# A change to a kernel

A Trainium2 kernel in raw Bass. Each change is traced through the code before it is run; then its result is given, and at the end why.

## The inputs

From the reference program:

~~~python
kernel_name = 'mk_adj_ffn_d1_adj_r2_7227b1'
~~~

The reference program's inputs, by name, type and shape:

~~~text
x: float32 [1354, 256]
adj: float32 [1354, 1354]
L0_gnn_Wq: float32 [256, 256]
L0_gnn_bq: float32 [256]
L0_gnn_Wk: float32 [256, 256]
L0_gnn_bk: float32 [256]
L0_gnn_Wv: float32 [256, 256]
L0_gnn_bv: float32 [256]
L0_ffn_router_w: float32 [256, 8]
L0_ffn_router_b: float32 [8]
L0_ffn_w1: float32 [8, 256, 512]
L0_ffn_b1: float32 [8, 512]
L0_ffn_wg: float32 [8, 512, 512]
L0_ffn_bg: float32 [8, 512]
L0_ffn_wv: float32 [8, 512, 512]
L0_ffn_bv: float32 [8, 512]
L0_ffn_w2: float32 [8, 512, 256]
L0_ffn_b2: float32 [8, 256]
~~~

## The kernel

This version passes the check below. Parts that the changes do not touch are left out, as marked.

~~~python
from contextlib import ExitStack
import concourse.bass as bass
from concourse import mybir
P = 128
ALU = mybir.AluOpType
ACT = mybir.ActivationFunctionType
AX_X = mybir.AxisListType.X
F32 = mybir.dt.float32
F32R = mybir.dt.float32r
BF16 = mybir.dt.bfloat16
I32 = mybir.dt.int32
U32 = mybir.dt.uint32
EPS = 1e-5
# ... lines 14 to 19 left out
def wait_apart(eng, passed, *waits):
    for sem, value in waits:
        wait(eng, sem, value)
    if any(not isinstance(value, int) for _, value in waits):
        eng.sem_inc(passed)
def pipeline(eng, step, first, last, total):
    for s in range(first):
        step(s)
    with eng.Fori(first, last) as s:
        step(s)
    for s in range(last, total):
        step(s)
def attention_then_top2_experts(
    nc, x, adj, Wq, bq, Wk, bk, Wv, bv, router_w, router_b, w1, b1, wg, bg, wv, bvv, w2, b2, out
):
    N, D = x.shape
    E, _, H = w1.shape
    TOPK = 2
    TILES = -(-N // P)
    LAST = N - (TILES - 1) * P
    KD, KH = D // P, H // P
    REGION = TILES * P + P
    BLOCKS = (TOPK * N + E - 1 + E * (P - 1)) // P
    MATS = 2 * E
# ... lines 44 to 49 left out
    W2_SIZE = KH * D
# ... lines 51 to 55 left out
    B_SLOTS = 3
    ROWS = 4
    VW = D + 2
# ... lines 59 to 65 stand in the diff
    def span(t, n):
        return slice(t * P, t * P + n)
    with ExitStack() as ctx:
        def sem(name):
            return ctx.enter_context(nc.semaphore(name))
# ... lines 71 to 87 left out
        x1 = keep.place("x1", [P, TILES, D])
        xn2_all_at = keep.at
        xn2_all = keep.place("xn2_all", [P, TILES, D])
# ... lines 91 to 103 left out
        b1rows = keep.place("b1rows", [E * KH, P])
        b1T = keep.place("b1T", [P, E * KH])
# ... lines 106 to 119 left out
        mv = keep.place("mv", [P, TILES, 2])
        rs = keep.place("rs", [P, 6, TILES])
# ... lines 122 to 132 left out
        count = keep.place("count", [P, 8, E])
# ... lines 134 to 143 left out
        bqk = keep.place("bqk", [P, 2, KD])
# ... lines 145 to 196 left out
        wqk = [before_probs.place(f"wqk_{s}", [P, KD, D], F32R) for s in ("hi", "lo")]
# ... lines 198 to 205 left out
        after = Area(att_at, keep.at)
# ... lines 207 to 211 left out
        bT = [[moe.place(f"bT{i}_{s}", [P, KD, P], F32R) for s in ("hi", "lo")] for i in range(2)]
# ... lines 213 to 215 left out
        gT = [[moe.place(f"gT{i}_{s}", [P, KH, P], F32R) for s in ("hi", "lo")] for i in range(2)]
        picked = moe.place("picked", [P, TILES, TOPK, D])
        ps = ctx.enter_context(nc.psum_tensor("ps", [P, 8, BANK], F32))
# ... lines 219 to 233 left out
        x_in = [sem(f"x_in{g}") for g in range(len(GROUPS))]
        wv_in, wqk_in, bq_in = sem("wv_in"), sem("wqk_in"), sem("bq_in")
        small_in, adj_in = sem("small_in"), sem("adj_in")
        bias_in, b1_in = sem("bias_in"), sem("b1_in")
        cleared = sem("cleared")
# ... lines 239 to 245 stand in the diff
        b1T_mm, row_done = sem("b1T_mm"), sem("row_done")
        bv_added = sem("bv_added")
        v_mm, v_hi, v_lo = sem("v_mm"), sem("v_hi"), sem("v_lo")
# ... lines 249 to 281 left out
        gathered = [[sem(f"gathered{t}_{k}") for k in range(TOPK)] for t in range(TILES)]
        part_added, added, result_out = sem("part_added"), sem("added"), sem("result_out")
        pool_passed, ys_cleared = sem("pool_passed"), sem("ys_cleared")
        def r32(ap):
            return ap.bitcast(F32)
        def experts_of(engine, s):
            return nc.values_load_multi_w_load_instructions(
                step_experts[0:1, s + 2, :], engines=[engine], min_val=0, max_val=E - 1)[1]
        NEWTON2 = 7
        ROUTED = 7
        def newton(wait_ge, engine, t, n):
            var, y, tmp = ln2[:n, 0:1], ln2[:n, 1:2], ln2[:n, 2:3]
            wait_ge(rough_done, t + 1)
            engine.tensor_scalar(var, var, -0.5, None, ALU.mult).then_inc(newton2, 1)
            for i in range(3):
                wait_ge(newton2, NEWTON2 * t + 2 * i + 1)
# ... lines 298 to 323 stand in the diff
        @block.sync
        def _(sp):
            def load_small(dst, src):
# ... lines 327 to 329 left out
            def load_adj(t):
                n = width(t)
# ... lines 332 to 341 left out
            def load_first_row(j):
                if j > 0:
                    sp.wait_ge(acc_done, KH * (j - 1) + 1)
                else:
                    sp.wait_ge(consts, 3)
                sp.dma_start(first_row[0:1, :], (bg, bvv)[j % 2][j // 2:j // 2 + 1, :]).then_inc(first_row_in, 16)
# ... lines 348 to 351 left out
            def store_product(i):
                e, c = i // 4, i % 4 * H
                sp.wait_ge(prod_done, i + 1)
                if e == 0:
                    sp.dma_start(first_products[:, AT_LO + c:AT_LO + c + H], r32(ring_lo[:, i % 2, :])
                                 ).then_inc(prod_out[i % 2], 16)
                    sp.dma_start(first_products[:, AT_HI + c:AT_HI + c + H], r32(ring_hi[:, i % 2, :])
# ... lines 359 to 361 left out
            for g, (t0, n) in enumerate(GROUPS):
                whole = n if t0 + n < TILES else n - 1
                sp.dma_start(x1[:, t0:t0 + whole, :],
                             x[t0 * P:(t0 + whole) * P, :].rearrange("(t p) d -> p t d", p=P)
# ... lines 366 to 371 stand in the diff
            load_small(bv_row[:, :], bv.rearrange("(a n) -> a n", a=1).broadcast_to([P, D]))
            load_small(rb[:, :], router_b.rearrange("(a n) -> a n", a=1).broadcast_to([P, E]))
            load_small(rw[:, :, :], router_w.rearrange("(k p) e -> p k e", p=P))
# ... lines 375 to 380 left out
            load_first_row(1)
            store_product(0)
            load_first_row(2)
# ... lines 384 to 388 left out
            def load_weights(e):
                if e == 0:
                    for r in range(2):
                        sp.wait_ge(prod_out[r], 64)
                    sp.dma_start(r32(weights[:, 0, 0:2 * C_SIZE]), first_products).then_inc(prod_in[0], 16)
# ... lines 394 to 415 left out
            for s in range(TILES + 1):
                j = s + 1
                if s == 0:
                    load_first_row(3)
                store_bias_row(j)
                store_product(2 * j)
                if 0 < s and s + 1 < TILES:
                    sp.wait_ge(logits_done, s + 1)
# ... lines 424 to 434 stand in the diff
                                 zeros[:, :].rearrange("p (a d) -> p a d", a=1)
                                 .broadcast_to([P, (part.stop - part.start) // P, D])).then_inc(ys_cleared, 16)
# ... lines 437 to 462 left out
            store_product(2 * MATS - 2)
            store_bias_row(MATS - 1)
            load_bias(2)
            store_product(2 * MATS - 1)
# ... lines 467 to 474 left out
            for t in range(TILES):
                n = width(t)
                sp.wait_ge(added, t + 1)
                sp.dma_start(out[span(t, n), :], x1[:n, t, :]).then_inc(result_out, 16)
# ... lines 479 to 481 left out
        def _(pool):
            G = nc.gpsimd
            G.memset(ident[:, :], 0.0).then_inc(zeros_set, 1)
            G.memset(tri[:, :], 1.0).then_inc(zeros_set, 1)
            G.memset(ones[:, :], 1.0).then_inc(zeros_set, 1)
            G.memset(ones_f[:, :], 1.0).then_inc(consts, 1)
            G.memset(zeros[:, :], 0.0).then_inc(consts, 1)
            G.memset(first_row[:, :], 0.0).then_inc(consts, 1)
            pool.wait_ge(zeros_set, 3)
            G.affine_select(out=ident[:, :], in_=ident[:, :], compare_op=ALU.not_equal, fill=1.0,
                            base=0, pattern=[[-1, P]], channel_multiplier=1).then_inc(consts, 1)
            G.affine_select(out=tri[:, :], in_=tri[:, :], compare_op=ALU.is_gt, fill=0.0,
                            base=0, pattern=[[1, P]], channel_multiplier=-1).then_inc(consts, 1)
            G.tensor_copy(ones_r[:, :], ones[:, :]).then_inc(consts, 1)
            G.iota(iota8[:, :], pattern=[[1, E]], base=0, channel_multiplier=0,
                   allow_small_or_imprecise_dtypes=True).then_inc(consts, 1)
            G.iota(region_base[:, :], pattern=[[REGION, E]], base=0, channel_multiplier=0,
                   allow_small_or_imprecise_dtypes=True).then_inc(consts, 1)
            G.iota(thresholds[:, :, :], pattern=[[0, E], [P, TILES]], base=0, channel_multiplier=0,
                   allow_small_or_imprecise_dtypes=True).then_inc(consts, 1)
            G.iota(block_no[:, :], pattern=[[1, 32]], base=0, channel_multiplier=0,
                   allow_small_or_imprecise_dtypes=True).then_inc(consts, 1)
            G.memset(up_to[:, :, :], 1.0).then_inc(zeros_set, 1)
            G.memset(tiles_to[:, :, :], 1.0).then_inc(zeros_set, 1)
            pool.wait_ge(zeros_set, 5)
            G.affine_select(out=tiles_to[:, :, :], in_=tiles_to[:, :, :], compare_op=ALU.is_ge, fill=0.0,
                            base=0, pattern=[[1, TILES], [-1, TILES]], channel_multiplier=0
                            ).then_inc(consts, 1)
            G.affine_select(out=up_to[:, :, :], in_=up_to[:, :, :], compare_op=ALU.is_ge, fill=0.0,
# ... lines 511 to 517 stand in the diff
                                ALU.subtract).then_inc(m_lo, 1)
            def sum_lo(j):
                pool.wait_ge(acc_hi_done, j + 1)
                G.tensor_tensor(acc_lo[j % ACCS][:, :], acc[j % ACCS][:, :], r32(acc_hi[j % 2][:, :]),
                                ALU.subtract).then_inc(acc_lo_done, 1)
            def matrix_lo(j):
                pool.wait_ge(m_hi, j + 1)
                pool.wait_ge(acc_done, KH * (j + 1))
                for k in range(KH):
                    chunk_lo(j, k)
            def count_tile(t):
                pool.wait_ge(rank_mm, t + 1)
                pool.wait_ge(counted_done, t + 1)
                G.tensor_tensor(counted[:width(t), :], counted[:width(t), :], chosen[:width(t), t % 2, :], ALU.add
                                ).then_inc(counted_done, 1)
            def scatter(t):
                n = width(t)
                pool.wait_ge(rows_cleared, 16 * (t + 1))
                pool.wait_ge(posi_done, t + 1)
                for k in range(TOPK):
# ... lines 538 to 544 stand in the diff
                chunk_lo(0, k)
            sum_lo(0)
            for j in (1, 2):
# ... lines 548 to 554 left out
            for s in range(1, TILES + 1):
                if 0 <= s - 2:
                    newton(pool.wait_ge, G, s - 2, P)
# ... lines 558 to 565 left out
            pool.wait_ge(m_hi, MATS)
            pool.wait_ge(acc_done, KH * (MATS - 1) + 2)
            for k in range(2):
                chunk_lo(MATS - 1, k)
# ... lines 570 to 572 left out
            def product_lo(e):
                if e == 0:
                    pool.wait_ge(prod_in[0], 16)
                    pool.sem_inc(prod_lo)
                    return
                if e >= SLOTS:
                    pool.wait_ge(prod_in[e % SLOTS], 16 * (e // SLOTS + 1))
                    G.tensor_copy(weights[:, e % SLOTS, AT_HI:AT_HI + C_SIZE],
                                  landed[:, e % SLOTS, AT_LO:AT_LO + C_SIZE]).then_inc(prod_hi, 1)
                pool.wait_ge(prod_hi, e)
                G.tensor_tensor(weights[:, e % SLOTS, AT_LO:AT_LO + C_SIZE],
                                landed[:, e % SLOTS, AT_LO:AT_LO + C_SIZE],
                                r32(weights[:, e % SLOTS, AT_HI:AT_HI + C_SIZE]), ALU.subtract).then_inc(prod_lo, 1)
            def down_lo(e):
                if e >= SLOTS:
                    pool.wait_ge(w2_in[e % SLOTS], 16 * (e // SLOTS + 1))
                    G.tensor_copy(weights[:, e % SLOTS, AT_HI2:AT_HI2 + W2_SIZE],
                                  landed[:, e % SLOTS, AT_LO2:AT_LO2 + W2_SIZE]).then_inc(w2_hi, 1)
                pool.wait_ge(w2_hi, e + 1)
                G.tensor_tensor(weights[:, e % SLOTS, AT_LO2:AT_LO2 + W2_SIZE],
                                landed[:, e % SLOTS, AT_LO2:AT_LO2 + W2_SIZE],
                                r32(weights[:, e % SLOTS, AT_HI2:AT_HI2 + W2_SIZE]), ALU.subtract).then_inc(w2_lo, 1)
# ... lines 595 to 600 left out
            def add_first(t):
# ... lines 602 to 606 left out
                G.tensor_tensor(x1[:n, t, :], x1[:n, t, :], picked[:n, t, 0, :], ALU.add).then_inc(part_added, 1)
            for k in range(TOPK):
                for t in range(TILES):
# ... lines 610 to 613 left out
                    n = width(t)
                    done = pool.value_load(needs[0:1, k, t:t + 1], min_val=1, max_val=BLOCKS)
                    pool.wait_ge(y_out, 16 * done)
                    pool.sem_inc(pool_passed)
# ... lines 618 to 622 left out
        def _(act):
# ... lines 624 to 627 left out
            def q_part(t):
                n = width(t)
# ... lines 630 to 636 left out
            def sum_hi(j):
                act.wait_ge(acc_done, KH * (j + 1))
                if j >= 2:
                    act.wait_ge(bias_mm, j - 1)
                copy(acc_hi[j % 2][:, :], acc[j % ACCS][:, :]).then_inc(acc_hi_done, 1)
            def w1_hi(e, r, bank):
                act.wait_ge(w1T_mm, 2 * e + r + 1)
                if e >= 2:
                    act.wait_ge(prod_mm, 4 * (e - 1))
                copy(w1T[e % 2][0][:, 2 * r:2 * r + 2, :], by_k(ps[:, bank, :], 2)).then_inc(w1T_hi, 1)
# ... lines 647 to 656 left out
                    copy(ring_hi[:, i % 2, :], ps[:, bank_of(i), :]).then_inc(first_hi, 1)
                else:
                    copy(ring[:, i % 2, :], ps[:, bank_of(i), :]).then_inc(prod_done, 1)
# ... lines 660 to 671 stand in the diff
                w = width(t)
                act.wait_ge(xnT_done, t + 1)
                copy(xT[0][:, :, span(t, w)], by_k(ps[:, t % 2, 0:D], KD)[:, :, 0:w]).then_inc(xT_hi, 1)
            def v_part(t):
                w = width(t)
                act.wait_ge(v_mm, t + 1)
                copy(v[:w, t, 0, :], ps[:w, 2 + t % 2, 0:D]).then_inc(v_hi, 1)
            def keep_q(g):
                t0, n = GROUPS[g]
                cols = slice(t0 * P, min(N, (t0 + n) * P))
                act.wait_ge(small_done, 3)
                for m in range(KD):
                    act.wait_ge(q_mm, KD * g + m + 1)
                    nc.scalar.activation(qT[:, m, cols], ps[:, 6 + m, 0:cols.stop - cols.start], ACT.Identity,
# ... lines 686 to 710 stand in the diff
                    act.wait_ge(q_sum, KD)
                    q_part(0)
                if t == 6:
                    matrix_hi(1)
                    keep_product(0)
                if t == 7:
                    sum_hi(0)
# ... lines 718 to 720 left out
                if t == 9:
                    sum_hi(1)
            keep_q(2)
            def xn2T_part(t):
                n = width(t)
# ... lines 726 to 728 left out
            def pT_part(t, c):
                n = width(t)
                k0, kn = GROUPS[c]
                act.wait_ge(pT_mm, len(GROUPS) * t + c + 1)
# ... lines 733 to 748 left out
            def probabilities(t):
                n = width(t)
# ... lines 751 to 754 left out
            def tiles(s):
                j = s + 1
                if 0 <= s - 3:
# ... lines 758 to 771 stand in the diff
                    probabilities(s)
                else:
                    xn2T_part(TILES - 2)
# ... lines 775 to 780 left out
            w1_hi(1, 0, SPARE)
            w1_hi(1, 1, MISC)
            sum_hi(2)
# ... lines 784 to 789 left out
            matrix_hi(MATS - 1)
            xn2T_part(TILES - 1)
            keep_bias_row(LATE, MIX)
            w1_hi(LATE // 2 + 1, LATE % 2, COMB)
            keep_product(2 * LATE)
            sum_hi(MATS - 1)
# ... lines 796 to 816 left out
            keep_product(2 * MATS - 2)
# ... lines 818 to 820 left out
            def experts(s):
# ... lines 822 to 836 left out
                if 0 <= s - 1 < BLOCKS:
# ... lines 838 to 840 left out
                    copy(gT[(s - 1) % 2][0][:, :, :], by_k(ps[:, BANK_GT[(s - 1) % 2], :], KH)).then_inc(gT_hi, 1)
# ... lines 842 to 848 left out
        def _(pe):
# ... lines 850 to 863 left out
            pe.wait_ge(wqk_in, 48)
# ... lines 865 to 871 left out
            def turn_biases():
# ... lines 873 to 876 left out
                for m in range(KD):
                    for k in range(KD):
                        last = nc.tensor.matmul(ps[:, 7, TURNED + m:TURNED + m + 1], wk_raw[:, k, m * P:(m + 1) * P],
                                                bqk[:, 0, k:k + 1], start=k == 0, stop=k == KD - 1)
# ... lines 881 to 888 stand in the diff
                                               xn2_all[:w, t, k * P:(k + 1) * P], ident[:w, :w])
                last.then_inc(xnT_done, 1)
            def turn_w1(e, r, bank):
                if r == 0:
                    pe.wait_ge(w1_in, 16 * (e + 1))
                for k in range(2):
                    for d in range(KD):
                        last = nc.tensor.transpose(ps[:, bank, k * D + d * P:k * D + (d + 1) * P],
                                                   w1raw[:, d, (2 * r + k) * P:(2 * r + k + 1) * P], ident[:, :])
                last.then_inc(w1T_mm, 1)
# ... lines 899 to 903 left out
            def multiply(j, d, chunks=range(KH)):
                pe.wait_ge(m_lo, KH * j + chunks[-1] + 1)
                pe.wait_ge(w1T_lo, 2 * (j // 2 + 1))
                e = j // 2
                last = product(ps[:, bank_of(2 * j + d), :],
                               [(both(w1T[e % 2], slice(None), k, slice(d * P, (d + 1) * P)),
                                 (hi[j % HIS][:, k, :], lo[j % RAWS][:, k, :])) for k in chunks],
                               begins=0 in chunks, ends=KH - 1 in chunks)
                if KH - 1 in chunks:
                    last.then_inc(prod_mm, 1)
            def value_rows(t):
                w = width(t)
                pe.wait_ge(xT_lo, t + 1)
# ... lines 917 to 923 left out
            def queries(g):
                t0, n = GROUPS[g]
                cols = slice(t0 * P, min(N, (t0 + n) * P))
                for m in range(KD):
                    if g > 0:
                        pe.wait_ge(q_sum, KD * (g - 1) + m + 1)
                    else:
                        pe.wait_ge(small_done, 4)
                        pe.wait_ge(wqk_lo, 1)
                    product(ps[:, 6 + m, 0:cols.stop - cols.start],
                            [(both(wqk, slice(None), k, slice(m * P, (m + 1) * P)),
# ... lines 935 to 938 left out
            for t in range(TILES):
# ... lines 940 to 942 left out
                if t == 0:
                    pe.wait_ge(b1_in, 16)
# ... lines 945 to 957 stand in the diff
                    multiply(0, 1)
            queries(2)
            def scores_of(t):
                n = width(t)
# ... lines 962 to 971 left out
            def turn_probs(t, c):
                n = width(t)
                k0, kn = GROUPS[c]
                pe.wait_ge(exp_done, t + 1)
                if c == 2:
                    pe.wait_ge(pT_lo, len(GROUPS) * t + 1)
                else:
                    wait(pe, pT_lo, len(GROUPS) * t)
# ... lines 980 to 983 left out
                for k in range(k0, k0 + kn):
                    w = width(k)
# ... lines 986 to 988 left out
            def route(t):
                n = width(t)
# ... lines 991 to 999 left out
            def rank(t):
                n = width(t)
# ... lines 1002 to 1006 left out
                else:
                    pe.wait_ge(pT_lo, len(GROUPS) * TILES)
# ... lines 1009 to 1022 left out
            def mix(t):
# ... lines 1024 to 1026 left out
                for k in range(TILES):
                    c = k // PER
                    if k % PER == 0:
                        pe.wait_ge(pT_lo, len(GROUPS) * t + c + 1)
# ... lines 1031 to 1076 left out
            pe.wait_ge(q_sum, KD * len(GROUPS))
# ... lines 1078 to 1134 left out
            def experts(s):
                e_y, e_gu = experts_of(mybir.EngineType.PE, s)
                if 0 <= s < BLOCKS:
# ... lines 1138 to 1141 left out
                    else:
                        pe.wait_ge(prod_done, 2 * MATS - 2 + 2 * s)
# ... lines 1144 to 1146 left out
                if 0 <= s < BLOCKS:
                    if s >= 2:
                        pe.wait_ge(gated_done, s - 1)
                    elif s == 0:
                        pe.wait_ge(prod_done, 2 * MATS)
                    against(ps[:, BANK_U[s % 2], :], bT[s % 2], e_gu, (AT_HI + KD * H, AT_LO + KD * H), H, KD
                            ).then_inc(u_mm, 1)
                if 0 <= s - 1 < BLOCKS:
# ... lines 1155 to 1158 left out
                    else:
                        pe.wait_ge(experts_set, 2)
                        pe.wait_ge(bias_row_done, MATS)
                    for k in range(KH):
# ... lines 1163 to 1165 left out
                if 0 <= s - 2 < BLOCKS:
# ... lines 1167 to 1171 left out
                    against(ps[:, BANK_Y, 0:D], gT[b % 2], e_y, (AT_HI2, AT_LO2), D, KH).then_inc(y_mm, 1)
# ... lines 1173 to 1176 left out
        def _(dve):
            V = nc.vector
            def sub(o, a, b):
                return V.tensor_tensor(o, a, b, ALU.subtract)
            MAGIC = float(0x5f3759df)
            def rough_rsqrt(y, var):
                return V.tensor_scalar(y.bitcast(I32), var.bitcast(I32), -0.5, MAGIC, ALU.mult, ALU.add)
            V.memset(mv[:, :, :], 1.0).then_inc(mv_done, 1)
# ... lines 1185 to 1189 left out
            def statistics(g):
                t0, n = GROUPS[g]
                dve.wait_ge(x_in[g], 16 if t0 + n < TILES else 32)
                for t in range(t0, t0 + n):
                    V.bn_stats(stats[:width(t), t, :], x1[:width(t), t, :]).then_inc(stat_done, 1)
                dve.wait_ge(mv_done, t0 + 1)
                for t in range(t0, t0 + n):
# ... lines 1197 to 1207 stand in the diff
                V.tensor_scalar(row_add[:w, t:t + 1], ps[:w, 2 + t % 2, D:D + 1], bqk_sum[:w, :], SCALE,
                                ALU.add, ALU.mult).then_inc(row_done, 1)
                sub(v[:w, t, 1, :], ps[:w, 2 + t % 2, 0:D], r32(v[:w, t, 0, :])).then_inc(v_lo, 1)
            def x_rest(t):
                w = width(t)
                dve.wait_ge(xT_hi, t + 1)
                sub(xT[1][:, :, span(t, w)], ps[:, t % 2, 0:D].rearrange("p (k n) -> p k n", k=KD)[:, :, 0:w],
                    r32(xT[0][:, :, span(t, w)])).then_inc(xT_lo, 1)
            def q_rest(t):
                n = width(t)
                dve.wait_ge(q_hi, t + 1)
                sub(qs[1][:, :, :n], qT[:, :, span(t, n)], r32(qs[0][:, :, :n])).then_inc(q_lo, 1)
            def gather_bias(j, chunks=range(KH)):
                e, buf = j // 2, raw[j % RAWS]
                for k in chunks:
                    if k > 0:
                        dve.wait_ge(acc_done, KH * j + k)
                    else:
                        dve.wait_ge(raw_in[j % RAWS], 16 * (j // RAWS + 1))
                        dve.wait_ge(first_row_in, 16 * (j + 1))
                        if j >= ACCS:
                            dve.wait_ge(bias_mm, j - ACCS + 1)
                    V.scalar_tensor_tensor(acc[j % ACCS][:, :], buf[:, k, :], b1T[:, e * KH + k:e * KH + k + 1],
                                           first_row[:, :] if k == 0 else acc[j % ACCS][:, :], ALU.mult, ALU.add
                                           ).then_inc(acc_done, 1)
            def w1_rest(e, r, bank):
                dve.wait_ge(w1T_hi, 2 * e + r + 1)
                sub(w1T[e % 2][1][:, 2 * r:2 * r + 2, :], ps[:, bank, :].rearrange("p (k n) -> p k n", k=2),
                    r32(w1T[e % 2][0][:, 2 * r:2 * r + 2, :])).then_inc(w1T_lo, 1)
            def first_rest(i):
                dve.wait_ge(first_hi, i + 1)
# ... lines 1239 to 1248 stand in the diff
            dve.wait_ge(wqk_mm, 1)
            V.tensor_copy(bk_turned[:, :, :], ps[:, 4:7:2, D:VW]).then_inc(small_done, 1)
            dve.wait_ge(bq_in, 16)
            V.tensor_tensor(bqk_each[:, :], bqk[:, 0, :], wk_raw[:, :, D], ALU.mult).then_inc(bqk_mult, 1)
            dve.wait_ge(wvT_hi, 2)
            dve.wait_ge(small_done, 1)
            sub(wvT[1][:, :, D:VW], bk_turned[:, :, :], r32(wvT[0][:, :, D:VW])).then_inc(wvT_lo, 1)
            x_rest(0)
            x_rest(1)
            dve.wait_ge(small_mm, 1)
            V.tensor_copy(bqk_sum[:, :], ps[:, 7, 66:67]).then_inc(small_done, 1)
# ... lines 1260 to 1285 stand in the diff
                if t == 7:
                    gather_bias(1, (1, 2))
                    q_rest(0)
                if t == 8:
                    gather_bias(1, (3,))
                    first_rest(1)
            def pT_rest(t, c):
                n = width(t)
                k0, kn = GROUPS[c]
                dve.wait_ge(pT_hi, len(GROUPS) * t + c + 1)
                for rows, ks, kc in ((P, k0, kn if k0 + kn < TILES else kn - 1),
                                     (LAST, TILES - 1, 1 if k0 + kn == TILES else 0)):
                    if kc:
                        o = sub(pT[1][:rows, ks:ks + kc, :n],
                                ps[:rows, 3 + c % 2, :].rearrange("p (k n) -> p k n", n=P)
                                [:, ks - k0:ks - k0 + kc, 0:n],
                                r32(pT[0][:rows, ks:ks + kc, :n]))
                o.then_inc(pT_lo, 1)
            def normalise2(t):
                n = width(t)
# ... lines 1306 to 1309 left out
                V.tensor_scalar(xn2_all[:n, t, :], x1[:n, t, :], mv2[:n, 0:1], ln2[:n, 1:2],
                                ALU.subtract, ALU.mult).then_inc(xn2_done, 1)
            def choose(t):
                n = width(t)
                dve.wait_ge(router_mm, t + 1)
                V.tensor_tensor(scores_all[:n, t, :], ps[:n, MISC, 256:256 + E], rb[:n, :], ALU.add
# ... lines 1316 to 1334 left out
            def place_tile(t):
# ... lines 1336 to 1343 left out
                V.tensor_tensor(hot_place[:n, :, :], hot_all[:n, t, :, :],
                                place_in[:n, :].rearrange("p (a e) -> p a e", a=1)
                                .broadcast_to([n, TOPK, E]), ALU.mult).then_inc(rank_hot, 1)
                dve.wait_ge(rank_hot, t + 1)
                V.tensor_reduce(pos_all[:n, t, :], hot_place[:n, :, :], AX_X, ALU.add).then_inc(pos_done, 1)
                dve.wait_ge(pos_done, t + 1)
                V.tensor_copy(posi_all[:n, t, :], pos_all[:n, t, :]).then_inc(posi_done, 1)
            def add_mix(t):
                n = width(t)
# ... lines 1353 to 1355 left out
                V.scalar_tensor_tensor(x1[:n, t, :], ps[:n, MIX, 0:D], rowinv[:n, :], x1[:n, t, :],
                                       ALU.mult, ALU.add).then_inc(mix_sum, 1)
                dve.wait_ge(mix_sum, t + 1)
                V.bn_stats(st2[:n, :], x1[:n, t, :]).then_inc(ln2_step, 1)
# ... lines 1360 to 1363 left out
                V.tensor_scalar(ln2[:n, 0:1], mv2[:n, 1:2], EPS, None, ALU.add).then_inc(ln2_step, 1)
                dve.wait_ge(ln2_step, 3 * t + 3)
                rough_rsqrt(ln2[:n, 1:2], ln2[:n, 0:1]).then_inc(rough_done, 1)
            def logits(t):
                n = width(t)
                dve.wait_ge(adj_in, 16 * (t + 1))
                dve.wait_ge(scores_mm, t + 1)
                V.tensor_tensor_reduce(out=probs[:n, :], in0=flat[:n, 0:N], in1=adj_sb[:n, :],
                                       scale=2.0, scalar=-3.0e38, op0=ALU.add, op1=ALU.max,
                                       accum_out=rowmax[:n, :]).then_inc(logits_done, 1)
                dve.wait_ge(logits_done, t + 1)
                V.tensor_scalar(negmax[:n, 0:1], rowmax[:n, :], row_add[:n, t:t + 1], -1.0, ALU.add, ALU.mult
                                ).then_inc(negmax_done, 1)
                dve.wait_ge(negmax_done, 2 * t + 1)
                V.tensor_scalar(negmax[:n, 1:2], negmax[:n, 0:1], row_add[:n, t:t + 1], None, ALU.add
                                ).then_inc(negmax_done, 1)
            def tiles(s):
# ... lines 1381 to 1383 left out
                n = width(s - 1)
                V.reciprocal(rowinv[:n, :], rowsum[:n, :]).then_inc(inv_done, 1)
                if 0 <= s - 3:
# ... lines 1387 to 1392 stand in the diff
                    gather_bias(s + 3, range(KH // 2, KH))
                pT_rest(s - 1, 2)
                if s < TILES:
                    logits(s)
                w1_rest(j // 2 + 1, j % 2, COMB)
# ... lines 1398 to 1401 left out
                if s == TILES:
                    gather_bias(MATS - 1, range(KH // 2))
                add_mix(s - 1)
                if s == TILES - 1:
                    gather_bias(MATS - 2, range(KH // 2))
            def last_rest(chunks):
                for k in chunks:
                    sub(lo[(MATS - 1) % RAWS][:, k, :], raw[(MATS - 1) % RAWS][:, k, :],
                        r32(hi[(MATS - 1) % HIS][:, k, :])).then_inc(m_lo, 1)
            dve.wait_ge(consts, 12)
            dve.wait_ge(row_done, TILES)
            gather_bias(2)
            logits(0)
            first_rest(2)
            w1_rest(1, 0, SPARE)
# ... lines 1417 to 1423 stand in the diff
            newton(dve.wait_ge, V, TILES - 1, LAST)
            normalise2(TILES - 1)
            choose(TILES - 2)
            place_tile(TILES - 3)
            w1_rest(LATE // 2 + 1, LATE % 2, COMB)
            gather_bias(MATS - 1, (2,))
            choose(TILES - 1)
            V.tensor_tensor(late_hot[:, :, :], hot_all[:, :, 0, E - 2:E], hot_all[:, :, 1, E - 2:E], ALU.add
                            ).then_inc(chosen_done, 1)
            place_tile(TILES - 2)
            gather_bias(MATS - 1, (3,))
            place_tile(TILES - 1)
            dve.wait_ge(m_lo, KH * (MATS - 1) + 2)
            last_rest((2, 3))
            dve.wait_ge(acc_hi_done, MATS)
            dve.wait_ge(acc_lo_done, MATS - 1)
            sub(acc_lo[(MATS - 1) % ACCS][:, :], acc[(MATS - 1) % ACCS][:, :], r32(acc_hi[(MATS - 1) % 2][:, :])
                ).then_inc(acc_lo_done, 1)
            steps = [0]
            def table(ins):
                steps[0] += 1
                ins.then_inc(tab, 1)
                dve.wait_ge(tab, steps[0])
            nblk, upto, weight, ends, shift = (count[:, i, :] for i in range(5))
            last = count[:, 5, 0:1]
# ... lines 1449 to 1457 left out
            table(V.tensor_reduce(nblk, over[:, :, :], AX_X, ALU.add))
            table(V.tensor_scalar(nblk, nblk, 1.0, None, ALU.max))
            table(V.tensor_tensor(spread[:, :, :], up_to[:, :, :],
                                  nblk.rearrange("p (a e) -> p a e", a=1).broadcast_to([P, E, E]), ALU.mult))
            table(V.tensor_reduce(upto, spread[:, :, :], AX_X, ALU.add))
            table(V.tensor_scalar(weight, nblk, -float(P), float(REGION), ALU.mult, ALU.add))
            table(V.tensor_scalar(last, upto[:, E - 1:E], -1.0, None, ALU.add))
# ... lines 1465 to 1467 left out
            table(V.tensor_tensor(p1, p0, over_blocks(weight), ALU.mult))
            table(V.tensor_reduce(row, p1, AX_X, ALU.add))
            V.scalar_tensor_tensor(block_row[:, 0:BLOCKS], b, float(P), row, ALU.mult, ALU.add).then_inc(rows_done, 1)
# ... lines 1471 to 1475 left out
            sub(gate_e[:, :, :], scores_all[:, :, :], over_experts(gate_s[:, 0, :])).then_inc(gate_in, 1)
# ... lines 1477 to 1514 left out
            dve.sem_inc(tables_done)
            def add_second(t):
# ... lines 1517 to 1519 left out
                V.scalar_tensor_tensor(x1[:n, t, :], picked[:n, t, 1, :], gates[:n, 1, t:t + 1],
                                       x1[:n, t, :], ALU.mult, ALU.add).then_inc(added, 1)
            def bias_part(e, p):
                return tile_of(bias[:, :, B_AT[p]:B_AT[p] + B_SIZES[p]], e % B_SLOTS, P)
            def experts(s):
# ... lines 1525 to 1530 left out
                if s + 1 < BLOCKS:
                    dve.wait_ge(bT_hi, s + 2)
                    sub(bT[(s + 1) % 2][1][:, :, :], ps[:, BANK_B, 0:D].rearrange("p (k n) -> p k n", n=P),
                        r32(bT[(s + 1) % 2][0][:, :, :])).then_inc(bT_lo, 1)
# ... lines 1535 to 1544 left out
                if 0 <= s - 1 < BLOCKS:
                    b = s - 1
                    dve.wait_ge(gT_hi, b + 1)
                    sub(gT[b % 2][1][:, :, :], ps[:, BANK_GT[b % 2], :].rearrange("p (k n) -> p k n", n=P),
                        r32(gT[b % 2][0][:, :, :])).then_inc(gT_lo, 1)
# ... lines 1550 to 1577 left out
~~~

## The check

Each version is built for the chip and then run in the instruction-level simulator with its race detector on. The run must end, and the outputs must be finite and agree with the reference within bounds. A version can fail by a data race, a semaphore race, a deadlock, NaN or inf, wrong values, a read of memory that it has not written, or a refusal by the build. The simulator fills memory that was never written with NaN and refuses most reads of bytes that still belong to an earlier tile. The race detector takes semaphore waits and drains, with what follows from them, as order. Queue order serves between TensorE's matmuls and transposes, except in the row-tile case below; on another engine it does not order a compute instruction's write after an earlier compute instruction's read, whatever the distance. It also counts as data races, when nothing orders them, two engines on one PSUM bank and 32-partition quadrant, reads included; two matmuls from different row tiles of one tiling mode into one bank and quadrant; and two Pool instructions in which different Q7 cores both read or both write the same 16 partitions, the cores being counted from each operand's start partition. A wait on an engine's compute instruction covers its earlier compute instructions. Most reads of SBUF or PSUM bytes last written under another tensor's name are refused, padding included.

## Change 1, to the kernel above

~~~diff
--- before.py
+++ after.py
@@ -59,7 +59,7 @@
     CHUNKS = [(c, min(BANK, N - c)) for c in range(0, N, BANK)]
     PER = BANK // P
     GROUPS = [(g, min(PER, TILES - g)) for g in range(0, TILES, PER)]
-    FACTORS = [(0, 2 * PER), (2 * PER, TILES - 2 * PER)]
+    FIRST = 2
     SCALE = float(D) ** -0.5
     def width(t):
         return LAST if t == TILES - 1 else P
@@ -239,7 +239,7 @@
         zeros_set, consts = sem("zeros_set"), sem("consts")
         stat_done, mv_done = sem("stat_done"), sem("mv_done")
         rough1, newton1, factors_done = sem("rough1"), sem("newton1"), sem("factors_done")
-        xn_done, xnT_done, xT_hi, xT_lo = sem("xn_done"), sem("xnT_done"), sem("xT_hi"), sem("xT_lo")
+        xn_done, xn_last_done, xnT_done, xT_hi, xT_lo = sem("xn_done"), sem("xn_last_done"), sem("xnT_done"), sem("xT_hi"), sem("xT_lo")
         wqk_mm, wqk_hi, wqk_lo = sem("wqk_mm"), sem("wqk_hi"), sem("wqk_lo")
         wvT_mm, wvT_hi, wvT_lo = sem("wvT_mm"), sem("wvT_hi"), sem("wvT_lo")
         bqk_mult, small_mm, small_done = sem("bqk_mult"), sem("small_mm"), sem("small_done")
@@ -298,26 +298,6 @@
                 engine.tensor_scalar(tmp, y, y, var, ALU.mult, ALU.mult).then_inc(newton2, 1)
                 wait_ge(newton2, NEWTON2 * t + 2 * i + 2)
                 engine.tensor_scalar(y, tmp, 1.5, y, ALU.add, ALU.mult).then_inc(newton2, 1)
-        def factors_of(g):
-            t0, n = FACTORS[g]
-            return [mv[:, t0:t0 + n, 0], mv[:, t0:t0 + n, 1]] + [rs[:, i, t0:t0 + n] for i in range(4)]
-        def finish_factors(wait_ge, engine, g, queue):
-            mean, _, var, y, tmp, shift = factors_of(g)
-            count = 14 * g
-            def step(ins):
-                nonlocal count
-                count += 1
-                ins.then_inc(newton1, 1)
-                wait_ge(newton1, count)
-            wait_ge(rough1, 2 * g + 2)
-            for _ in range(3):
-                step(engine.tensor_tensor(tmp, y, y, ALU.mult))
-                step(engine.tensor_tensor(tmp, tmp, var, ALU.mult))
-                step(engine.tensor_scalar(tmp, tmp, -0.5, 1.5, ALU.mult, ALU.add))
-                step(engine.tensor_tensor(y, tmp, y, ALU.mult))
-            step(engine.tensor_tensor(tmp, mean, y, ALU.mult))
-            step(engine.tensor_scalar(shift, tmp, -1.0, None, ALU.mult))
-            queue.sem_inc(factors_done)
         PASSES = ((1, 0), (0, 1), (0, 0))
         block = ctx.enter_context(nc.Block())
         n_small = [0]
@@ -366,6 +346,7 @@
                              ).then_inc(x_in[g], 16)
             sp.dma_start(x1[:LAST, TILES - 1, :], x[(TILES - 1) * P:N, :]).then_inc(x_in[-1], 16)
             sp.dma_start(b1rows[:, :], b1.rearrange("e (k p) -> (e k) p", p=P)).then_inc(b1_in, 16)
+            sp.wait_ge(wqk_in, 32)
             load_w1(0)
             load_raw(0)
             load_first_row(0)
@@ -424,11 +405,13 @@
                     load_adj(s + 1)
                 if j % 2 == 1 and j // 2 + 2 < E:
                     load_w1(j // 2 + 2)
-                if s + 4 < MATS:
+                if 0 < s and s + 4 < MATS:
                     load_first_row(s + 4)
                 store_product(2 * j + 1)
                 if j + RAWS < MATS:
                     load_raw(j + RAWS)
+                if s == 0:
+                    load_first_row(s + 4)
                 if s < CLEARS:
                     part = slice(s * CLEAR * P, min(BLOCKS, (s + 1) * CLEAR) * P)
                     sp.dma_start(ys[part, :].rearrange("(b p) d -> p b d", p=P),
@@ -511,7 +494,10 @@
                             base=0, pattern=[[1, E], [-1, E]], channel_multiplier=0).then_inc(consts, 1)
             def add_bv(t):
                 w = width(t)
-                pool.wait_ge(xn_done, t + 1)
+                if t < FIRST:
+                    pool.wait_ge(xn_done, t + 1)
+                else:
+                    pool.wait_ge(xn_last_done, t - FIRST + 1)
                 G.tensor_tensor(x1[:w, t, :], x1[:w, t, :], bv_row[:w, :], ALU.add).then_inc(bv_added, 1)
             def chunk_lo(j, k):
                 G.tensor_tensor(lo[j % RAWS][:, k, :], raw[j % RAWS][:, k, :], r32(hi[j % HIS][:, k, :]),
@@ -538,7 +524,13 @@
                     pool.indirect_dma_start(
                         out=xs, out_offset=bass.IndirectOffsetOnAxis(ap=posi_all[:n, t, k:k + 1], axis=0),
                         in_=xn2_all[:n, t, :], in_offset=None).then_inc(scattered, 16)
-            finish_factors(pool.wait_ge, G, 1, pool)
+            def x_rows(t):
+                w = width(t)
+                G.tensor_scalar(xn2_all[:w, t, :], x1[:w, t, :], rs[:w, 1, t:t + 1], rs[:w, 3, t:t + 1],
+                                ALU.mult, ALU.add).then_inc(xn_last_done, 1)
+            pool.wait_ge(factors_done, 1)
+            for t in range(FIRST, TILES):
+                x_rows(t)
             pool.wait_ge(m_hi, 1)
             for k in range(KH):
                 pool.wait_ge(acc_done, k + 1)
@@ -660,12 +652,12 @@
             with nc.allow_non_contiguous_dma("bk as a column"):
                 act.dma_start(wv_raw[:, :, :], Wv.rearrange("(k p) d -> p k d", p=P)).then_inc(wv_in, 16)
                 act.dma_start(wk_raw[:, :, D], bk.rearrange("(k p) -> p k", p=P)).then_inc(wqk_in, 16)
+                act.dma_start(bqk[:, 0, :], bq.rearrange("(k p) -> p k", p=P)).then_inc(bq_in, 16)
                 act.dma_start(wk_raw[:, :, 0:D], Wk.rearrange("(k p) d -> p k d", p=P)).then_inc(wqk_in, 16)
                 act.dma_start(wq_raw[:, :, :], Wq.rearrange("(k p) d -> p k d", p=P)).then_inc(wqk_in, 16)
-                act.dma_start(bqk[:, 0, :], bq.rearrange("(k p) -> p k", p=P)).then_inc(bq_in, 16)
             def x_rows(t):
                 w = width(t)
-                act.wait_ge(factors_done, 1 if t < 2 * PER else 2)
+                act.wait_ge(factors_done, 1)
                 nc.scalar.activation(xn2_all[:w, t, :], x1[:w, t, :], ACT.Identity,
                                      bias=rs[:w, 3, t:t + 1], scale=rs[:w, 1, t:t + 1]).then_inc(xn_done, 1)
             def x_hi(t):
@@ -686,25 +678,21 @@
                                          bias=bq_turned[:, m:m + 1], scale=SCALE / 2).then_inc(q_sum, 1)
             act.wait_ge(wvT_mm, 1)
             copy(wvT[0][:, :, 0:D], by_k(ps[:, 5, :], KD)).then_inc(wvT_hi, 1)
-            x_rows(0)
-            x_rows(1)
+            for t in range(FIRST):
+                x_rows(t)
             act.wait_ge(small_done, 1)
             copy(wvT[0][:, :, D:VW], bk_turned[:, :, :]).then_inc(wvT_hi, 1)
-            x_hi(0)
-            x_rows(2)
-            x_hi(1)
             act.wait_ge(wqk_mm, 1)
             copy(wqk[0][:, :, :], ps[:, 4:7:2, 0:D]).then_inc(wqk_hi, 1)
-            x_rows(3)
+            x_hi(0)
+            x_hi(1)
             for t in range(TILES):
                 if t + 2 < TILES:
                     x_hi(t + 2)
                 v_part(t)
-                if t + 4 < TILES:
-                    x_rows(t + 4)
                 if t == 2:
-                    w1_hi(0, 0, 4)
-                    w1_hi(0, 1, 5)
+                    w1_hi(0, 0, 5)
+                    w1_hi(0, 1, 4)
                 if t == 3:
                     matrix_hi(0)
                     keep_q(0)
@@ -758,14 +746,14 @@
                     xn2T_part(s - 3)
                 pT_part(s - 1, 0)
                 pT_part(s - 1, 1)
-                if s == 1:
-                    sum_hi(3)
                 keep_bias_row(j, MIX)
                 matrix_hi(s + 3)
                 keep_product(2 * j)
                 pT_part(s - 1, 2)
                 if s + 1 < TILES:
                     q_part(s + 1)
+                if s == 1:
+                    sum_hi(3)
                 sum_hi(s + 3)
                 w1_hi(j // 2 + 1, j % 2, COMB)
                 if s < TILES:
@@ -881,8 +869,10 @@
                 last.then_inc(small_mm, 1)
             def transpose_x(t):
                 w = width(t)
-                pe.wait_ge(xn_done, t + 1)
-                if t >= 2:
+                if t < FIRST:
+                    pe.wait_ge(xn_done, t + 1)
+                else:
+                    pe.wait_ge(xn_last_done, t - FIRST + 1)
                     pe.wait_ge(xT_lo, t - 1)
                 for k in range(KD):
                     last = nc.tensor.transpose(ps[:, t % 2, k * P:k * P + w],
@@ -945,13 +935,14 @@
                     pe.wait_ge(small_done, 3)
                     nc.tensor.transpose(ps[:, 7, 0:E * KH], b1rows[:, :], ident[:E * KH, :E * KH]).then_inc(b1T_mm, 1)
                 if t == 2:
+                    turn_w1(0, 0, 5)
                     pe.wait_ge(wqk_lo, 1)
-                    turn_w1(0, 0, 4)
-                    turn_w1(0, 1, 5)
+                    turn_w1(0, 1, 4)
                 if t == 3:
                     queries(0)
                 if t == 6:
-                    multiply(0, 0)
+                    for k in range(KH):
+                        multiply(0, 0, range(k, k + 1))
                 if t == 7:
                     queries(1)
                 if t == 8:
@@ -1197,11 +1188,27 @@
                     dve.wait_ge(stat_done, t + 1)
                     V.bn_aggr(mv[:width(t), t, :], stats[:width(t), t, :]).then_inc(mv_done, 1)
                 dve.wait_ge(mv_done, t0 + n + 1)
-            def rough_factors(g):
-                _, var, half, y, _, _ = factors_of(g)
-                V.tensor_scalar(half, var, EPS, None, ALU.add).then_inc(rough1, 1)
-                dve.wait_ge(rough1, 2 * g + 1)
-                rough_rsqrt(y, half).then_inc(rough1, 1)
+            def factors():
+                mean = mv[:, :, 0]
+                var, y, tmp, shift = (rs[:, i, :] for i in range(4))
+                count = 0
+                def step(ins):
+                    nonlocal count
+                    count += 1
+                    ins.then_inc(newton1, 1)
+                    dve.wait_ge(newton1, count)
+                V.tensor_scalar(var, mv[:, :, 1], EPS, None, ALU.add).then_inc(rough1, 1)
+                dve.wait_ge(rough1, 1)
+                rough_rsqrt(y, var).then_inc(rough1, 1)
+                dve.wait_ge(rough1, 2)
+                for _ in range(3):
+                    step(V.tensor_tensor(tmp, y, y, ALU.mult))
+                    step(V.tensor_tensor(tmp, tmp, var, ALU.mult))
+                    step(V.tensor_scalar(tmp, tmp, -0.5, 1.5, ALU.mult, ALU.add))
+                    step(V.tensor_tensor(y, tmp, y, ALU.mult))
+                step(V.tensor_tensor(tmp, mean, y, ALU.mult))
+                step(V.tensor_scalar(shift, tmp, -1.0, None, ALU.mult))
+                dve.sem_inc(factors_done)
             def v_rows(t):
                 w = width(t)
                 dve.wait_ge(v_hi, t + 1)
@@ -1239,10 +1246,9 @@
                 if i >= 2:
                     dve.wait_ge(prod_out[i % 2], out_count(i - 2))
                 sub(ring_lo[:, i % 2, :], ps[:, bank_of(i), :], r32(ring_hi[:, i % 2, :])).then_inc(prod_done, 1)
-            statistics(0)
-            statistics(1)
-            rough_factors(0)
-            finish_factors(dve.wait_ge, V, 0, dve)
+            for g in range(len(GROUPS)):
+                statistics(g)
+            factors()
             dve.wait_ge(wvT_hi, 1)
             sub(wvT[1][:, :, 0:D], ps[:, 5, :].rearrange("p (k n) -> p k n", k=KD), r32(wvT[0][:, :, 0:D])
                 ).then_inc(wvT_lo, 1)
@@ -1260,26 +1266,21 @@
             V.tensor_scalar(bq_turned[:, :], ps[:, 7, 64:64 + KD], SCALE / 2, None, ALU.mult).then_inc(small_done, 1)
             dve.wait_ge(small_done, 2)
             dve.wait_ge(cleared, 5)
+            dve.wait_ge(wqk_hi, 1)
+            sub(wqk[1][:, :, :], ps[:, 4:7:2, 0:D], r32(wqk[0][:, :, :])).then_inc(wqk_lo, 1)
             for t in range(TILES):
                 if t + 2 < TILES:
                     x_rest(t + 2)
                 v_rows(t)
-                if t == 0:
-                    statistics(2)
-                    rough_factors(1)
                 if t == 1:
-                    dve.wait_ge(wqk_hi, 1)
-                    sub(wqk[1][:, :, :], ps[:, 4:7:2, 0:D], r32(wqk[0][:, :, :])).then_inc(wqk_lo, 1)
                     dve.wait_ge(b1T_mm, 1)
                     V.tensor_copy(b1T[:, :], ps[:, 7, 0:E * KH]).then_inc(small_done, 1)
                 if t == 2:
-                    w1_rest(0, 0, 4)
-                    w1_rest(0, 1, 5)
+                    w1_rest(0, 0, 5)
+                    w1_rest(0, 1, 4)
                     dve.wait_ge(small_done, 4)
                 if t == 3:
-                    gather_bias(0, (0, 1))
-                if t in (4, 5):
-                    gather_bias(0, (t - 2,))
+                    gather_bias(0)
                 if t == 6:
                     gather_bias(1, (0,))
                     first_rest(0)
@@ -1387,6 +1388,8 @@
                     choose(s - 3)
                 if 0 <= s - 2:
                     normalise2(s - 2)
+                if s == 1:
+                    gather_bias(3)
                 if s < TILES:
                     gather_bias(s + 3)
                 else:
@@ -1417,7 +1420,6 @@
             w1_rest(1, 1, MISC)
             q_rest(1)
             first_rest(3)
-            gather_bias(3)
             for s in range(1, TILES + 1):
                 tiles(s)
             LATE = TILES + 2
~~~

### Trace

1. Hunks in order.
- `FACTORS` becomes `FIRST = 2`.
- New semaphore `xn_last_done`.
- `factors_of` and `finish_factors` go.
- SP gains `sp.wait_ge(wqk_in, 32)` before `load_w1(0)`.
- `load_first_row(4)` moves later in SP's trip s=0.
- Pool `add_bv` waits on `xn_last_done` for t >= 2.
- Pool's factor work is replaced by `x_rows(t)` for t >= 2.
- ACT issues the bq load before Wk and Wq; its `x_rows` covers only t = 0, 1; the `wqk` copy precedes `x_hi(0)`; the w1 banks swap to 5, 4; `sum_hi(3)` moves after `q_part(2)`.
- PE `transpose_x` follows the new semaphore, `turn_w1(0, 0, 5)` precedes the `wqk_lo` wait, and `multiply(0, 0)` runs by chunk.
- DVE computes all factors, subtracts `wqk` before the loop, runs `gather_bias(0)` whole at t=3, and moves `gather_bias(3)` into `tiles(1)`.

2. Factors. Do the counts fit? `mv_done` gets 1 from the memset and one per `bn_aggr`, and `statistics` waits for `t0 + n + 1`. After the last group every `mv` column is written, the memset covering the last tile's unused rows. `rough1` is waited at 1 and 2. `newton1` rises 12 in three rounds and 2 more, 14, each step waited for. `dve.sem_inc(factors_done)` therefore stands behind a wait for the last write of `rs[:, 3, :]`. ACT and Pool both wait for 1. Rows agree: `y` is `rs[:, 1]` and `shift` is `rs[:, 3]`, the two that `x_rows` reads.

3. Pool `x_rows`. Is the operand legal and ordered? The instruction touches only SBUF, and its two [P, 1] scalars come from the same `rs` tensor. `x1` has landed, since DVE waited on every `x_in` before `factors_done`. For t=2 the increment brings `xn_last_done` to 1, and `add_bv(2)` waits for 2-2+1 = 1 before rewriting `x1`. For t=9 both say 8. For t=0, 1 ACT's reads are covered by `xn_done` 1 and 2. DVE's `bn_stats` reads precede `factors_done`. All operands start at partition 0, so each core keeps to its own partitions.

4. `transpose_x`. For t=2 it waits for `xn_last_done` 1 and `xT_lo` 1, the release of bank 0 by `x_rest(0)`. For t=9 it waits for 8 and 8. The old `t >= 2` guard is kept by `FIRST = 2`.

5. ACT order. Can putting `wqk_hi` before `x_hi(0)` close a cycle? ACT already waited for `small_done` 1, which DVE raises only after `wqk_mm` 1. The wait on `wqk_mm` is thus already met. DVE's `wqk` subtraction needs only that copy and comes after `x_rest(1)`, which needs `x_hi(1)`. No backward edge appears in the printed lines.

6. Banks 4 and 5. Bank 5 held the `wvT` product. ACT copied it early and DVE subtracted it before `x_rest(0)`. PE has passed `pe.wait_ge(xT_lo, t + 1)` in `value_rows` by trip t=2 (at least for t=1), and a wait on a DVE instruction covers DVE's earlier ones. DVE's subtraction itself waited for ACT's copy. So `turn_w1(0, 0, 5)` overwrites a released bank. Bank 4 holds `wqk` columns; its transpose stands after `pe.wait_ge(wqk_lo, 1)`. ACT and DVE both use 5 then 4, matching PE.

7. `multiply(0, 0, range(k, k + 1))`. For k=0 the wait is `m_lo` 1 with `begins` true; for the last chunk it is `m_lo` KH, `ends` true, and only there does `prod_mm` rise. The count stays one per product, and the chunks are consecutive on PE.

8. `gather_bias(0)` at t=3. `b1T` is written at t=1 and `small_done` 4 is waited for at t=2. Each k > 0 waits for `acc_done` k. Pool's `chunk_lo(0, k)` still waits for k+1, which DVE reaches with no Pool work but what stands earlier in Pool's queue.

9. `gather_bias(3)`. Does SP still feed it? `load_first_row(3)` waits for `acc_done` 2·KH+1, from gather 2. `load_first_row(4)` waits for 3·KH+1, now raised in `tiles(1)`, and SP has by then passed `store_product(3)` and `load_raw(1 + RAWS)`. Gather 3 needs load 3, issued earlier in the same trip; gather 4 then needs load 4. Had load 4 kept its place, SP would have blocked before `load_raw`, so the move fits. ACT's `sum_hi(3)` comes after DVE's gather and before `sum_hi(4)`, and writes `acc_hi[1]` after `bias_mm` 2. Pool's `sum_lo(3)` and the PE bias products are left out, so their places cannot be checked.

10. `sp.wait_ge(wqk_in, 32)`. Which increments meet it? ACT issues three DMAs on `wqk_in`: bk as a column, Wk, and Wq, 16 each. The printed issue lines have no wait between them. The only printed earlier wait is PE's 48, the whole total, which no mixture can counterfeit. The new wait takes 32 of 48.

11. Could the ACT queue order make 32 mean bk and Wk? The Trainium skill, on DMA, states that completion is not FIFO per issuing engine, and that with DMAs in flight sharing one semaphore a partial count can be filled by a later DMA's engines. So 32 can come from bk+Wk, from bk+Wq, from Wk+Wq, or from a mixture of all three. That is a wait different increments can meet, and the Wq increment is unordered with it.

12. Does any data depend on it? `load_w1(0)` writes `w1raw`, not `wk_raw`, so the wait looks like a throttle keeping the HBM traffic for Wk first. No wrong value follows. The check nevertheless counts the wait itself as a race. The kernel otherwise keeps separate semaphores (`bq_in`, `x_in[g]`, `raw_in` by slot) or gates the next DMA (`first_row_in` behind `acc_done`). `bq_in` moving forward is harmless: it has its own semaphore and is waited in full at 16.

13. Weighing. The arithmetic, banks and ring orders examined close. The one open place is the partial wait at 32 on a semaphore three unordered DMAs raise. It lies near SP's start, is reached on every schedule, and would be met first. The forecast is a semaphore race; the remaining doubt is whether the detector takes DMAs of one issuing queue as ordered.

Verdict before the run: it fails with a semaphore race (chance of passing: 27 in 100).

### Result

The version failed with a semaphore race.

~~~text
SemaphoreRace: SP (I-184) waits for semaphore $104 wqk_in >= 32, which can be met by Activation (I-1478) (incremented it to 16), Activation (I-1480) (incremented it to 32) and also by Activation (I-1480) (incremented it to 32), Activation (I-1481) (incremented it to 48): on hardware the wait may pass after either.
~~~

## Trying a fix

Steps 10 and 11 found this: SP I-184 waits for `wqk_in` ($104) at 32, and ACT's I-1478, I-1480 and I-1481 raise it to 48, unordered. One repair is a count that no mixture meets: the total, 48, which PE already uses, without another semaphore.

~~~diff
--- before.py
+++ after.py
@@ -347,5 +347,5 @@
             sp.dma_start(x1[:LAST, TILES - 1, :], x[(TILES - 1) * P:N, :]).then_inc(x_in[-1], 16)
             sp.dma_start(b1rows[:, :], b1.rearrange("e (k p) -> (e k) p", p=P)).then_inc(b1_in, 16)
-            sp.wait_ge(wqk_in, 32)
+            sp.wait_ge(wqk_in, 48)
             load_w1(0)
             load_raw(0)
~~~

All three printed increments are now needed, so none is left over to meet the wait early. The throttle before `load_w1(0)` stays, now covering Wq too. The three DMAs are issued without a printed wait on SP, so no cycle is expected. The remaining risk is a second fault hidden by the first, chiefly around the moved `gather_bias(3)` and `sum_hi(3)`, whose Pool and PE partners are left out. Chance of passing: 81 in 100.

The patched version passed the check.

The pass confirms that the partial wait was the fault, and the check found no second one with the wait at 48; the patched version was not run on a chip. The patch cures it, since 48 is the total. It gives up the overlap of `load_w1(0)` with the Wq transfer. A separate semaphore for Wq, with PE waiting for it and for `wqk_in` at 32 in place of 48, should keep that overlap; it was not run. The moved `gather_bias(3)` and `sum_hi(3)` passed only with the rest.

## Why change 1 failed

The deciding rule is that an increment which a wait did not count is safe when it is ordered after the wait, or after the increments that the wait counted. Wq's increment was ordered after neither. Before the change SP had no printed wait on `wqk_in`, and PE's printed wait takes the total, which leaves no increment uncounted.

On a chip the wait could pass early, but the next printed line, `load_w1(0)`, loads `w1raw` by the printed PE reader. SP's printed lines read neither `wk_raw` nor `wq_raw`, and PE waits for 48 itself. Only the timing of SP's loads would likely change; a chip was not run.

The trace in hindsight. Steps 10 and 11 decided it, and they hold. The message settles the doubt in step 13 whether the detector takes DMAs of one issuing queue as ordered: for the increments of these DMAs on `wqk_in` it does not.

Step 9 left the places of Pool's `sum_lo(3)` and the PE bias products unchecked, since those lines are left out, and said so; the patched version passed with them as they stand. Step 12's claim that `load_w1(0)` writes `w1raw` rests on PE's `w1_in` wait before reading `w1raw`, the body being left out. Step 6's release of bank 5 rested on a `value_rows` wait that is printed, though the call of `value_rows` is left out. Step 12 is wrong that the kernel otherwise keeps separate semaphores or gates the next DMA: `x_in[-1]` is raised by two DMAs with no wait between them, and DVE waits for their total, 32.

To carry over. When a change adds a wait on a semaphore that several DMAs raise, check that every increment which its value does not count is ordered after the wait or after the increments that it counts. Where neither holds, a partial count names no particular DMA, even when one engine issues them in order.
